# Splitting the row maxima into three bf16 parts moves from the vector engine to GpSimd in both attention passes

A Trainium2 kernel in raw Bass, reviewed for correctness before it was run.

## The reference

~~~python
import numpy as np
import jax
import jax.numpy as jnp
def _softmax(x, axis=-1):
    return jax.nn.softmax(x, axis=axis)
def _gelu(x):
    return jax.nn.gelu(x, approximate=True)
def _silu(x):
    return jax.nn.silu(x)
def _sigmoid(x):
    return jax.nn.sigmoid(x)
def _layernorm(x, axis=-1, eps=1e-05):
    m = jnp.mean(x, axis=axis, keepdims=True)
    v = jnp.var(x, axis=axis, keepdims=True)
    return (x - m) / jnp.sqrt(v + eps)
def _scatter_add(tgt, idx, src, axis=0):
    return tgt.at[idx].add(src)
def _segment_sum(src, seg, n):
    return jax.ops.segment_sum(src, seg, n)
kernel_name = 'mk_hybrid_d1_jaxref_r8_9e6b59'
def setup_inputs(seed: int=0):
    np.random.seed(seed)
    _w = jnp.asarray
    def _L0_attn_a_setup():
        import jax, jax.numpy as jnp
        import numpy as np
        NUM_HEADS = 16
        ROPE_BASE = 10000.0
        QK_GAIN_INIT = 12.0
        EPS = 1e-06
        ROPE_MASK = jnp.asarray(np.tile([1.0, 0.0], NUM_HEADS // 2), dtype=jnp.float32)
        def _rope_cos_sin(seqlen, head_dim, dtype):
            half = head_dim // 2
            inv_freq = ROPE_BASE ** (-jnp.arange(0, half, dtype=jnp.float32) / half)
            theta = jnp.arange(seqlen, dtype=jnp.float32)[:, None] * inv_freq[None, :]
            return (jnp.cos(theta).astype(dtype), jnp.sin(theta).astype(dtype))
        def _apply_rope(t, cos, sin):
            d2 = t.shape[-1] // 2
            t1, t2 = (t[..., :d2], t[..., d2:])
            c = cos[None, :, None, :]
            s = sin[None, :, None, :]
            return jnp.concatenate([t1 * c - t2 * s, t1 * s + t2 * c], axis=-1)
        def _unit_norm(t):
            return t * jax.lax.rsqrt(jnp.sum(t * t, axis=-1, keepdims=True) + EPS)
        key = jax.random.key(seed)
        k0, k1, k2 = jax.random.split(key, 3)
        B, S, Dm = (2, 256, 256)
        x = jax.random.normal(k0, (B, S, Dm), dtype=jnp.float32)
        w_qkv = jax.random.normal(k1, (Dm, 3 * Dm), dtype=jnp.float32) * Dm ** (-0.5)
        w_out = jax.random.normal(k2, (Dm, Dm), dtype=jnp.float32) * Dm ** (-0.5)
        q_gain = jnp.full((NUM_HEADS,), QK_GAIN_INIT, dtype=jnp.float32)
        return {'x': x, 'w_qkv': w_qkv, 'w_out': w_out, 'q_gain': q_gain}
    _L0_attn_a_in = _L0_attn_a_setup()
    def _L0_attn_b_setup():
        import jax, jax.numpy as jnp
        import numpy as np
        B, SQ, H = (2, 256, 256)
        NH = 16
        HN = H // NH
        key = jax.random.key(seed)
        ks = jax.random.split(key, 6)
        query = jax.random.normal(ks[0], (B, SQ, H), dtype=jnp.float32)
        k_in = jax.random.normal(ks[1], (B, SQ, H), dtype=jnp.float32)
        v_in = jax.random.normal(ks[2], (B, SQ, H), dtype=jnp.float32)
        Wqkv = jax.random.normal(ks[3], (3 * H, H), dtype=jnp.float32) * (1.0 / np.sqrt(H))
        Wproj = jax.random.normal(ks[4], (H, H), dtype=jnp.float32) * (1.0 / np.sqrt(H))
        bproj = jnp.zeros((H,), dtype=jnp.float32)
        return {'query': query, 'key': k_in, 'value': v_in, 'Wqkv': Wqkv, 'Wproj': Wproj, 'bproj': bproj}
    _L0_attn_b_in = _L0_attn_b_setup()
    def _L0_ffn_setup():
        import jax, jax.numpy as jnp
        import numpy as np
        B, T, D = (2, 128, 256)
        E, F, K = (64, 64, 4)
        S, HS = (2, 64 * 4)
        key = jax.random.key(seed)
        ks = jax.random.split(key, 9)
        s = 0.02
        f32 = jnp.float32
        return {'x': jax.random.normal(ks[0], (B, T, D), f32), 'router_w': jax.random.normal(ks[1], (D, E), f32) * s, 'router_bias': jnp.zeros((E,), f32), 'wg': jax.random.normal(ks[2], (E, D, F), f32) * s, 'wu': jax.random.normal(ks[3], (E, D, F), f32) * s, 'wd': jax.random.normal(ks[4], (E, F, D), f32) * s, 'swg': jax.random.normal(ks[5], (S, D, HS), f32) * s, 'swu': jax.random.normal(ks[6], (S, D, HS), f32) * s, 'swd': jax.random.normal(ks[7], (S, HS, D), f32) * s}
    _L0_ffn_in = _L0_ffn_setup()
    _d = {'L0_attn_a_x': _L0_attn_a_in['x'], 'L0_attn_a_w_qkv': _L0_attn_a_in['w_qkv'], 'L0_attn_a_w_out': _L0_attn_a_in['w_out'], 'L0_attn_a_q_gain': _L0_attn_a_in['q_gain'], 'L0_attn_b_key': _L0_attn_b_in['key'], 'L0_attn_b_value': _L0_attn_b_in['value'], 'L0_attn_b_Wqkv': _L0_attn_b_in['Wqkv'], 'L0_attn_b_Wproj': _L0_attn_b_in['Wproj'], 'L0_attn_b_bproj': _L0_attn_b_in['bproj'], 'L0_ffn_router_w': _L0_ffn_in['router_w'], 'L0_ffn_router_bias': _L0_ffn_in['router_bias'], 'L0_ffn_wg': _L0_ffn_in['wg'], 'L0_ffn_wu': _L0_ffn_in['wu'], 'L0_ffn_wd': _L0_ffn_in['wd'], 'L0_ffn_swg': _L0_ffn_in['swg'], 'L0_ffn_swu': _L0_ffn_in['swu'], 'L0_ffn_swd': _L0_ffn_in['swd']}
    _x0 = _d['L0_attn_a_x']
    _d['L0_attn_a_x'] = jax.random.normal(jax.random.fold_in(jax.random.key(seed), 1), (8, 256, 256), dtype=_x0.dtype)
    del _x0
    return _d
def reference(L0_attn_a_x, L0_attn_a_w_qkv, L0_attn_a_w_out, L0_attn_a_q_gain, L0_attn_b_key, L0_attn_b_value, L0_attn_b_Wqkv, L0_attn_b_Wproj, L0_attn_b_bproj, L0_ffn_router_w, L0_ffn_router_bias, L0_ffn_wg, L0_ffn_wu, L0_ffn_wd, L0_ffn_swg, L0_ffn_swu, L0_ffn_swd):
    def _L0_attn_a_ref(x, w_qkv, w_out, q_gain):
        import jax, jax.numpy as jnp
        import numpy as np
        NUM_HEADS = 16
        ROPE_BASE = 10000.0
        QK_GAIN_INIT = 12.0
        EPS = 1e-06
        ROPE_MASK = jnp.asarray(np.tile([1.0, 0.0], NUM_HEADS // 2), dtype=jnp.float32)
        def _rope_cos_sin(seqlen, head_dim, dtype):
            half = head_dim // 2
            inv_freq = ROPE_BASE ** (-jnp.arange(0, half, dtype=jnp.float32) / half)
            theta = jnp.arange(seqlen, dtype=jnp.float32)[:, None] * inv_freq[None, :]
            return (jnp.cos(theta).astype(dtype), jnp.sin(theta).astype(dtype))
        def _apply_rope(t, cos, sin):
            d2 = t.shape[-1] // 2
            t1, t2 = (t[..., :d2], t[..., d2:])
            c = cos[None, :, None, :]
            s = sin[None, :, None, :]
            return jnp.concatenate([t1 * c - t2 * s, t1 * s + t2 * c], axis=-1)
        def _unit_norm(t):
            return t * jax.lax.rsqrt(jnp.sum(t * t, axis=-1, keepdims=True) + EPS)
        B, S, Dm = x.shape
        H = NUM_HEADS
        D = Dm // H
        qkv = (x @ w_qkv).reshape(B, S, 3, H, D)
        q, k, v = (qkv[:, :, 0], qkv[:, :, 1], qkv[:, :, 2])
        q = _unit_norm(q)
        k = _unit_norm(k)
        cos, sin = _rope_cos_sin(S, D, x.dtype)
        m = ROPE_MASK[None, None, :, None]
        q = m * _apply_rope(q, cos, sin) + (1.0 - m) * q
        k = m * _apply_rope(k, cos, sin) + (1.0 - m) * k
        logits = jnp.einsum('bshd,bthd->bhst', q, k) * q_gain[None, :, None, None]
        causal = jnp.tril(jnp.ones((S, S), dtype=bool))
        logits = jnp.where(causal[None, None], logits, jnp.finfo(logits.dtype).min)
        attn = jax.nn.softmax(logits, axis=-1)
        y = jnp.einsum('bhst,bthd->bshd', attn, v).reshape(B, S, Dm)
        return y @ w_out
    def _L0_attn_b_ref(query, key, value, Wqkv, Wproj, bproj):
        import jax, jax.numpy as jnp
        import numpy as np
        B, SQ, H = (2, 256, 256)
        NH = 16
        HN = H // NH
        b, sq, h = query.shape
        nh, hn = (NH, HN)
        norm = 1.0 / jnp.sqrt(jnp.asarray(hn, query.dtype))
        x = jnp.transpose(query, (1, 0, 2)).reshape(sq * b, h)
        mixed = x @ Wqkv.T
        mixed = mixed.reshape(sq, b, nh, 3, hn)
        q = mixed[..., 0, :]
        k = mixed[..., 1, :]
        v = mixed[..., 2, :]
        q = q.reshape(sq, b * nh, hn).transpose(1, 0, 2)
        k = k.reshape(sq, b * nh, hn).transpose(1, 0, 2)
        v = v.reshape(sq, b * nh, hn).transpose(1, 0, 2)
        attn = jnp.einsum('gqd,gkd->gqk', q, k) * norm
        attn = jax.nn.softmax(attn, axis=-1)
        ctx = jnp.einsum('gqk,gkd->gqd', attn, v)
        ctx = ctx.reshape(nh, b, sq, hn)
        ctx = jnp.transpose(ctx, (2, 1, 0, 3)).reshape(sq * b, h)
        out = ctx @ Wproj.T + bproj
        out = out.reshape(sq, b, h)
        return jnp.transpose(out, (1, 0, 2))
    def _L0_ffn_ref(x, router_w, router_bias, wg, wu, wd, swg, swu, swd):
        import jax, jax.numpy as jnp
        import numpy as np
        B, T, D = (2, 128, 256)
        E, F, K = (64, 64, 4)
        S, HS = (2, 64 * 4)
        b, t, d = x.shape
        flat = x.reshape(b * t, d)
        n = flat.shape[0]
        logits = flat @ router_w
        scores = jax.nn.softmax(logits, axis=-1)
        _, topk_idx = jax.lax.top_k(logits + router_bias, K)
        topk_scores = jnp.take_along_axis(scores, topk_idx, axis=-1)
        topk_scores = topk_scores / topk_scores.sum(axis=-1, keepdims=True)
        comb = jnp.zeros((n, E), dtype=flat.dtype).at[jnp.arange(n)[:, None], topk_idx].set(topk_scores)
        g = jax.nn.silu(jnp.einsum('nd,edf->nef', flat, wg))
        u = jnp.einsum('nd,edf->nef', flat, wu)
        routed = jnp.einsum('ne,nef,efd->nd', comb, g * u, wd)
        sg = jax.nn.silu(jnp.einsum('nd,sdh->nsh', flat, swg))
        su = jnp.einsum('nd,sdh->nsh', flat, swu)
        shared = jnp.einsum('nsh,shd->nd', sg * su, swd)
        return (routed + shared).reshape(b, t, d)
    x = L0_attn_a_x
    x = x + _L0_attn_a_ref(_layernorm(x, axis=-1), L0_attn_a_w_qkv, L0_attn_a_w_out, L0_attn_a_q_gain)
    x = x + _L0_ffn_ref(_layernorm(x, axis=-1), L0_ffn_router_w, L0_ffn_router_bias, L0_ffn_wg, L0_ffn_wu, L0_ffn_wd, L0_ffn_swg, L0_ffn_swu, L0_ffn_swd)
    x = x + _L0_attn_b_ref(_layernorm(x, axis=-1), L0_attn_b_key, L0_attn_b_value, L0_attn_b_Wqkv, L0_attn_b_Wproj, L0_attn_b_bproj)
    x = x + _L0_ffn_ref(_layernorm(x, axis=-1), L0_ffn_router_w, L0_ffn_router_bias, L0_ffn_wg, L0_ffn_wu, L0_ffn_wd, L0_ffn_swg, L0_ffn_swu, L0_ffn_swd)
    return x
_drawn_inputs = setup_inputs
def setup_inputs(seed=0):
    import zlib
    import numpy as np
    out = dict(_drawn_inputs(seed))
    spreads = {'L0_attn_a_q_gain': (12.0, 0.2),
     'L0_attn_b_bproj': (0.0, 0.1),
     'L0_ffn_router_bias': (0.0, 0.8)}
    factors = {'L0_ffn_router_w': 8.0, 'L0_ffn_wg': 7.804, 'L0_ffn_wu': 7.742, 'L0_ffn_wd': 7.718}
    for name, (base, spread) in spreads.items():
        noise = np.random.default_rng([zlib.crc32(name.encode()), seed]).standard_normal(out[name].shape)
        drawn = base * np.exp(spread * noise) if base else spread * noise
        out[name] = jnp.asarray(drawn.astype(out[name].dtype))
    for name, factor in factors.items():
        out[name] = (out[name] * factor).astype(out[name].dtype)
    return out
~~~

## The kernel before

This version passed the check below.

Parts that the change does not touch are left out, as marked.

~~~python
from contextlib import ExitStack
import numpy as np
import concourse.bass as bass
from concourse import mybir
F32 = mybir.dt.float32
BF16 = mybir.dt.bfloat16
I32 = mybir.dt.int32
U32 = mybir.dt.uint32
ALU = mybir.AluOpType
ACT = mybir.ActivationFunctionType
AX = mybir.AxisListType
P = 128
B, S, D = 8, 256, 256
NT = B * S // P
TB = S // P
GT = 4
GROUPS = NT // GT
KC = D // P
H, HD = 16, 16
VW = 32
E, FF, K = 64, 64, 4
SH = 512
SC = SH // P
TERMS = [(0, 0), (0, 1), (1, 0), (1, 1), (0, 2), (2, 0)]
KR = len(TERMS) * HD
KM = KR + 24
NTILE = B * S * K // P + E
SLOTS = NTILE * P
EPS_LN, EPS_UNIT = 1e-5, 1e-6
GRING = 2 * TB * K
PAIRS = NTILE // 2
FIXED = PAIRS // 2
RING, XRING, YRING, FRING, GROUP = 4, 8, 4, 20, 4
FSLOTS, FGROUPS = FRING // GROUP, FIXED // GROUP
EMPTY = E + 128 * E
EARLY = 6
# ... lines 37 to 53 left out
def build(nc, t):
    with ExitStack() as ctx:
        def sb(name, shape, dt=F32):
            return ctx.enter_context(nc.sbuf_tensor(name, shape, dt))
        def signal(name, per_run=0):
            return Signal(ctx.enter_context(nc.semaphore(name)), per_run)
        X = sb("X", [P, NT, D])
# ... lines 61 to 76 left out
        hot = sb("hot", [P, H])
        mparts = sb("mparts", [P, 2, TB, 24], BF16)
        negmax = sb("negmax", [P, 2, S], BF16)
        rotm = sb("rotm", [P, P])
# ... lines 81 to 134 left out
        ytb = [arena[:, 1024 + 512 * i:1536 + 512 * i] for i in range(2)]
        mx = tmp[:, 8704:8736].rearrange("p (t h) -> p t h", h=H)
        hide = sb("hide", [P, 2 * P], BF16)
        masked = sb("masked", [P, 2, 3 * P], BF16)
        rs = tmp[:, 8752:8760]
        rem = tmp[:, 8760:8776]
        nmx = [sb(f"nmx{i}", [P, GT])[:, :] for i in range(2)]
        place_prod = spill[:, 0:1024]
# ... lines 143 to 179 left out
        ps = [ctx.enter_context(nc.psum_tensor(f"ps{i}", [P, 512], F32)) for i in range(8)]
# ... lines 181 to 195 left out
        vb_ready, vpad = signal("vb_ready", 8), signal("vpad", 1)
        s1_done, mx_ready, mT_done = signal("s1_done", 128), signal("mx_ready", 128), signal("mT_done", 16)
        hi_ready, rem_ready, mid_ready, lo_ready = (signal(n, 16) for n in ("hi_ready", "rem_ready", "mid_ready", "lo_ready"))
        hide_ready = signal("hide_ready")
        neg_out, neg_spread = signal("neg_out", 16), signal("neg_spread", 16)
# ... lines 201 to 226 left out
        FIRST = ("ident", "wqk0", "wv0")
        SECOND = ("gain", "headsum", "headsel", "rotm", "cs")
        CONSTS = [(cload, "cload"), (ident[:, :], "ident"), (rotm[:, :], "rotm"), (headsum[:, :], "headsum"), (headsel, "headsel"),
# ... lines 230 to 234 left out
        LATER = 16 * (len(CONSTS) - len(FIRST) - len(SECOND) - 1)
# ... lines 236 to 362 left out
            sp.wait_ge(stored.sem, 16 * NT // TB)
        @block.gpsimd
        def _(pool):
            pool.memset(mhalf[:, :], -0.5).then_inc(vpad.sem, 1)
            pool.wait_ge(vpad.sem, 1)
            def pause():
                pauses[0] += 1
                pool.memset(pause_at[:, :], 0.0).then_inc(paused.sem, 1)
                pool.wait_ge(paused.sem, pauses[0])
            for r in range(2):
                def mark_heads(i):
                    pool.tensor_copy(ks[i][KR:KM, :, :], hot[KR:KM, :].rearrange("p (h o) -> p h o", o=1).broadcast_to([KM - KR, H, S])
                                     ).then_inc(hot_ready.sem, 1)
                def root_quarter(q):
                    tiles = slice(4 * q, 4 * q + 4)
                    pool.wait_ge(*ve_ready(r, q + 1))
                    pool.tensor_tensor(rstd[:, tiles], ve[:, tiles], mhalf[:, tiles], ALU.pow).then_inc(rstd_ready.sem, 1)
                if r == 0:
                    root_quarter(0)
                    root_quarter(1)
                    pool.wait_ge(cload_in.sem, 16 * 7)
                    pool.tensor_copy(cb[:, :], cload).then_inc(cast_done.sem, 1)
                    pool.wait_ge(cast_done.sem, 1)
                    mark_heads(0)
                    pool.wait_ge(*hot_ready(r, 1))
                    root_quarter(2)
                    root_quarter(3)
                pool.wait_ge(*v_out(r, 8))
                pool.wait_ge(*p3_ready(r, B))
                for i in range(3):
                    pool.memset(vb[i][:, :, :, HD:HD + 1], 1.0)
                    pool.memset(vb[i][:, :, :, HD + 1:VW], 0.0).then_inc(vpad.sem, 1)
                pool.wait_ge(vpad.sem, 1 + 3 * (r + 1))
                def copy_v(b):
                    if b >= 2:
                        pool.wait_ge(*neg_spread(r, b * 2 - 2))
                    if b >= 3:
                        pool.wait_ge(*pv_done(r, (b - 2) * 4))
                    pool.tensor_copy(vb[b % 3][:, :, :, 0:HD], v_all[:, b * TB:(b + 1) * TB, :, :]).then_inc(vb_ready.sem, 1)
                def spread_maxima(b, q):
                    pool.wait_ge(*neg_out(r, b * 2 + q + 1))
                    pool.wait_ge(*vb_ready(r, min(b + 2, B)))
                    pool.tensor_copy(qs[b % 3][KR:KM, 8 * q:8 * q + 8, :],
                                     negmax[KR:KM, q:q + 1, :].broadcast_to([KM - KR, 8, S])).then_inc(neg_spread.sem, 1)
                def normal_rows(b):
                    tiles, nth = slice(b * TB, b * TB + TB), (4 if r == 0 else 0) + b + 1
                    pool.wait_ge(*ve_ready(r, nth))
                    pool.tensor_tensor(rstd[:, tiles], ve[:, tiles], mhalf[:, tiles], ALU.pow).then_inc(rstd_ready.sem, 1)
                    pool.wait_ge(*rstd_ready(r, nth))
                    for i in range(b * TB, b * TB + TB):
                        pool.tensor_scalar(xn_all[:, i, :], X[:, i, :], mv[:, i, 0:1], rstd[:, i:i + 1],
                                           ALU.subtract, ALU.mult).then_inc(rp_ready.sem, 1)
                    pool.wait_ge(*rp_ready(r, b * TB + TB))
                copy_v(0)
                copy_v(1)
                for s in range(B + 1):
                    if s >= 1:
                        spread_maxima(s - 1, 1)
                        if s + 1 < B:
                            copy_v(s + 1)
                    if s < B:
                        spread_maxima(s, 0)
                    if s < B and r == 1:
                        xb = X[:, s * TB:s * TB + TB, :]
                        pool.wait_ge(*neg_spread(r, 2 * s + 1))
                        pool.tensor_tensor(xb, xb, bproj[:, :].rearrange("p (a d) -> p a d", a=1).broadcast_to([P, TB, D]),
                                           ALU.add).then_inc(bias_added.sem, 1)
                        pool.wait_ge(bias_added.sem, s + 1)
                    if s == 0:
                        for i in range(2):
                            pool.wait_ge(*parts_stored[i](r, 128 * B // 2))
                    if s >= 2 and r == 0:
                        pool.wait_ge(*neg_spread(r, min(2 * s + 1, 2 * B)))
                        normal_rows(s - 2)
                pool.wait_ge(*neg_spread(r, 2 * B))
                if r == 1:
                    for b in range(B):
                        normal_rows(b)
                pool.wait_ge(zeroed.sem, 16 * B)
                for i in range(NT):
                    if r == 0 and i == TB:
                        normal_rows(B - 1)
                    if i % 4 == 0:
                        pool.wait_ge(*slot_ready(r, i // 4 + 1))
                    for k in range(K):
                        pool.indirect_dma_start(xd[:, :], bass.IndirectOffsetOnAxis(ap=slot[:, i, k:k + 1], axis=0),
                                                xn_all[:, i, :], None).then_inc(scattered.sem, 16)
                        pause()
                def load_rows(s):
                    i = s % XRING
                    if s % 2 == 0:
                        pool.dma_start(xpair[i], rows_of(xd, s)).then_inc(xd_in[i].sem, 16)
                    else:
                        pv = pool.value_load(te[0:1, over_pair(s // 2):over_pair(s // 2) + 1], min_val=0, max_val=EMPTY)
                        pool.dma_start(xpair[i], rows_of(xd, s), cond=(pv & 127) < E).then_inc(xd_in[i].sem, 16)
                def store_over(s):
                    pv = pool.value_load(te[0:1, over_pair(s // 2):over_pair(s // 2) + 1], min_val=0, max_val=EMPTY)
                    pool.wait_ge(*ya_ready(r, s + 1))
                    pool.wait_ge(*yv_ready(r, s + 1))
                    pool.dma_start(rows_of(yd, s), ypair[s % YRING], cond=(pv & 127) < E).then_inc(y_out[s % YRING].sem, 16)
                pool.wait_ge(*te_ready(r, 1))
                pool.wait_ge(*scattered(r, 16 * NT * K))
                pool.wait_ge(y_zeroed.sem, 16 * B)
                for s in range(XRING):
                    load_rows(s)
                for s in range(PAIRS):
                    if s + XRING < PAIRS:
                        pool.wait_ge(*eT_done(r, s + 1))
                        load_rows(s + XRING)
                    if s >= 3 and s % 2 == 0:
                        store_over(s - 3)
                store_over(PAIRS - 3)
                store_over(PAIRS - 1)
# ... lines 476 to 487 left out
        def _(pe):
# ... lines 489 to 506 left out
            for r in range(2):
                if r == 1:
                    barrier(pe, "pe")
                def scores(b, h):
                    i, n = b % 3, b * H + h
                    if h == 0:
                        pe.wait_ge(*stack_in[i](r, 16 * len(TERMS) * 2 * (b // 3 + 1)))
                    pe.wait_ge(*mx_ready(r, n - 2))
                    bank = score_bank(n)
                    for tt in range(TB):
# ... lines 517 to 645 left out
                def turn_maxima(b, q):
                    pe.wait_ge(*lo_ready(r, b * 2 + q + 1))
                    pe.wait_ge(*neg_out(r, b * 2 + q))
                    if r == 0 and q == 0:
                        pe.wait_ge(x_added.sem, max(b - 1, 0))
                    for tt in range(TB):
                        mm = pe.matmul(ps[7][KR:KM, tt * P:(tt + 1) * P], mparts[:, q, tt, :], identb, start=True, stop=True)
                    mm.then_inc(mT_done.sem, 1)
                def turn_normal(b):
                    pe.wait_ge(*rp_ready(r, b * TB + TB))
# ... lines 656 to 686 left out
                for s in range(B + 2):
                    first, second, third = s < B, 1 <= s <= B, s >= 2
                    for h in range(H + 1):
# ... lines 690 to 709 left out
                        if s == B and h == 0 and r == 0:
                            pe.wait_ge(*mx_ready(r, B * H))
                            turn_normal(0)
                            turn_normal(1)
# ... lines 714 to 854 left out
        def _(act):
# ... lines 856 to 866 left out
            for r in range(2):
# ... lines 868 to 950 left out
                def take_maxima(b, q):
                    act.wait_ge(*mT_done(r, b * 2 + q + 1))
                    act.wait_ge(*neg_spread(r, b * 2 + q - 1))
                    copy(negmax[KR:KM, q, :], ps[7][KR:KM, 0:S]).then_inc(neg_out.sem, 1)
# ... lines 955 to 1059 left out
        def _(dve):
# ... lines 1061 to 1082 left out
            def normalise(b, done):
                for tt in range(TB):
                    at = bass.ds(b * TB + tt, 1)
                    dve.tensor_scalar(xn[:, tt, :], X[:, at, :].rearrange("p a d -> p (a d)"),
                                      mv[:, at, 0:1].rearrange("p a o -> p (a o)"), rstd[:, at],
                                      ALU.subtract, ALU.mult).then_inc(done.sem, 1)
            def combine(run, b, i, terms=range(TB * K)):
                for m in terms:
# ... lines 1091 to 1104 left out
                dve.wait_ge(bstat_done.sem, (b + 1) * TB)
                settle()
                for tt in range(TB):
                    dve.bn_aggr(bmv[:, tt, :], bstats[:, tt, :]).then_inc(baggr_done.sem, 1)
                dve.wait_ge(baggr_done.sem, (b + 1) * TB)
                settle()
                dve.wait_ge(bsd_ready.sem, b)
                dve.tensor_scalar(bve[:, :], bmv[:, :, 1], EPS_LN, None, ALU.add).then_inc(bve_ready.sem, 1)
            def batch_scale(b):
                dve.wait_ge(bsd_ready.sem, b + 1)
                dve.wait_ge(*xn_ready(1, b * TB))
                dve.reciprocal(brstd[:, :], bsd[:, :]).then_inc(brstd_ready.sem, 1)
                dve.wait_ge(brstd_ready.sem, 2 * b + 1)
                settle()
                dve.scalar_tensor_tensor(out=bshift[:, :], in0=bmv[:, :, 0], scalar=-1.0, in1=brstd[:, :],
                                         op0=ALU.mult, op1=ALU.mult).then_inc(brstd_ready.sem, 1)
            def split_rest(b):
                dve.wait_ge(*p1_ready(1, b + 1))
                dve.wait_ge(*p2_ready(1, b))
                dve.wait_ge(*p3_ready(1, b))
                dve.tensor_tensor(res, qr[b % 2], pt[b % 2][:, 0, :], ALU.subtract).then_inc(res_ready.sem, 1)
            def split_last(b):
                dve.wait_ge(*p2_ready(1, b + 1))
                dve.tensor_tensor(pt[b % 2][:, 2, :], res, pt[b % 2][:, 1, :], ALU.subtract).then_inc(p3_ready.sem, 1)
            def late_gate(run, b, half):
                dve.wait_ge(*sth_ready(run, 2 * b + half + 1))
                dve.scalar_tensor_tensor(out=late_th[half], in0=late_th[half], scalar=1.0, in1=ps[4][:, :],
                                         op0=ALU.add, op1=ALU.mult).then_inc(sga_ready.sem, 1)
                dve.wait_ge(*sga_ready(run, 2 * b + half + 1))
                settle()
                dve.scalar_tensor_tensor(out=late_g[(b - EARLY) % 2][:, 2 * half:2 * half + 2, :].rearrange("p c n -> p (c n)"),
                                         in0=late_th[half], scalar=0.5, in1=ps[5][:, :],
                                         op0=ALU.mult, op1=ALU.mult).then_inc(sg_ready.sem, 1)
            def late_add(run, b):
                dve.wait_ge(*sd_done(run, b + 1))
                xb = X[:, b * TB:b * TB + TB, :]
                dve.tensor_tensor(xb, xb, ps[6][:, :].rearrange("p (t d) -> p t d", t=TB), ALU.add).then_inc(sx_added.sem, 1)
                dve.wait_ge(*sx_added(run, b + 1))
            for r in range(2):
                if r == 1:
                    barrier(dve, "dve")
                def maximum(b, h):
                    bank = score_bank(b * H + h)
                    dve.wait_ge(*s1_done(r, b * H + h + 1))
                    if causal(r):
                        dve.wait_ge(*mx_ready(r, b * H + h - 1))
                        for tt in range(TB):
                            ins = dve.tensor_tensor_reduce(masked[:, h % 2, tt * P:tt * P + tt * P + P], bank[:, tt * P:tt * P + tt * P + P],
                                                           hide[:, P - tt * P:2 * P], -1.0, 3.0e38, ALU.add, ALU.min, mx[:, tt, h:h + 1])
                    else:
                        ins = dve.tensor_reduce(mx[:, 0:TB, h], bank[:, :].rearrange("p (t n) -> p t n", t=TB), AX.X, ALU.max, negate=True)
                    ins.then_inc(mx_ready.sem, 1)
                def project_step(s, i, has):
                    if has[0]:
                        dve.wait_ge(*xT_done(r, s))
                        if isinstance(s, int) and s in (0, 2):
                            dve.wait_ge(*rstd_ready(r, s // 2 + 1))
                        normalise(s, xn_ready)
                    if isinstance(s, int) and s == 0:
                        quarter_stats(1)
                    if isinstance(s, int) and s == 1:
                        quarter_stats(2)
                        quarter_stats(3)
                    if isinstance(s, int) and s == 3:
                        dve.wait_ge(cast_done.sem, 1)
                        dve.memset(hide[:, 0:P], 0.0).then_inc(hide_ready.sem, 1)
                        dve.tensor_copy(hide[:, P:2 * P], mask_s).then_inc(hide_ready.sem, 1)
                        dve.wait_ge(hide_ready.sem, 2)
                    if has[2]:
                        roped = qf[i].rearrange("p (a n) -> p a n", a=2)[:, :, 0:S]
                        cos = cs[:, 0:1, :].broadcast_to([P, 2, S])
                        sin = cs[:, 1:2, :].broadcast_to([P, 2, S])
                        rt2 = rt.rearrange("p (a n) -> p a n", a=2)
                        dve.wait_ge(rot_done.sem, s - 1)
                        dve.tensor_tensor(rt2, ps[6][:, :].rearrange("p (a n) -> p a n", a=2), sin, ALU.mult).then_inc(rope_ready.sem, 1)
                        dve.tensor_tensor(roped, roped, cos, ALU.mult).then_inc(rope_ready.sem, 1)
                        dve.wait_ge(rope_ready.sem, (s - 1) * 2)
                        dve.tensor_tensor(roped, roped, rt2, ALU.add).then_inc(qf_ready.sem, 1)
                        if isinstance(s, int) and s == B + 1:
                            maximum(0, 2)
                            maximum(0, 3)
                    if has[1]:
                        dve.wait_ge(nrm_ready.sem, s)
                        dve.wait_ge(spread_done.sem, s - 1)
                        dve.reciprocal(rinv, nrm).then_inc(rinv_ready.sem, 1)
                    if has[2]:
                        n = s - 2
                        src, part = qf[i], pt[i]
                        dve.wait_ge(*p1_ready(r, n + 1))
                        dve.wait_ge(*p2_ready(r, n))
                        dve.wait_ge(*p3_ready(r, n))
                        dve.tensor_tensor(res, src, part[:, 0, :], ALU.subtract).then_inc(res_ready.sem, 1)
                        if isinstance(s, int) and s == B + 1:
                            maximum(0, 4)
                        dve.wait_ge(*p2_ready(r, n + 1))
                        dve.tensor_tensor(part[:, 2, :], res, part[:, 1, :], ALU.subtract).then_inc(p3_ready.sem, 1)
                    if has[1]:
                        raw, q = qr[1 - i], qf[1 - i]
# ... lines 1203 to 1213 left out
                if r == 0:
                    pipeline(dve, B, 2, 2, project_step)
                else:
                    late_gate(0, EARLY, 0)
                    for b in range(B):
                        combine(0, b, b % 2, range(0, 6))
                        if b >= 2:
                            split_rest(b - 2)
                        if b == 0:
                            late_gate(0, EARLY, 1)
                        if b == 1:
                            late_add(0, EARLY)
                        if b in (3, 4):
                            late_gate(0, EARLY + 1, b - 3)
                        if b == 5:
                            late_add(0, EARLY + 1)
                        combine(0, b, b % 2, range(6, TB * K))
                        batch_norm(b)
                        batch_scale(b)
                        if b >= 2:
                            split_last(b - 2)
                    split_rest(B - 2)
                    maximum(0, 0)
                    maximum(0, 1)
                    split_last(B - 2)
                    split_rest(B - 1)
                    maximum(0, 2)
                    maximum(0, 3)
                    split_last(B - 1)
                early_maxima = 5 if r == 0 else 4
                def group(b, g):
                    if g == 0 and r == 0:
                        dve.wait_ge(yT_done.sem, b)
                    dve.wait_ge(*oT_done(r, b * 4 + g + 1))
                    o4 = ps[6][:, 0:2 * P].rearrange("p (t j w) -> p t j w", t=TB, j=4)
                    rs3 = rs.rearrange("p (t j o) -> p t j o", t=TB, o=1)
                    dve.reciprocal(rs3, o4[:, :, :, HD:HD + 1]).then_inc(rs_ready.sem, 1)
                    dve.wait_ge(*rs_ready(r, b * 4 + g + 1))
                    if r == 0:
                        y4 = yrow.rearrange("p (t g j d) -> p t g j d", t=TB, g=4, j=4)[:, :, g, :, :]
                    else:
                        y4 = y_all.rearrange("p (b t) d -> p t b d", t=TB)[
                            :, :, (4 * g) % B:(4 * g) % B + 4, b * (2 * HD) + HD * (g // 2):b * (2 * HD) + HD * (g // 2) + HD]
                    dve.tensor_tensor(y4, o4[:, :, :, 0:HD], rs3.broadcast_to([P, TB, 4, HD]), ALU.mult).then_inc(y_ready.sem, 1)
                def split_maxima(b, q):
                    n = b * 2 + q
                    m = mx[:, 0:TB, 8 * q:8 * q + 8]
                    left = rem.rearrange("p (t h) -> p t h", t=TB)
                    hi, mid, lo = (mparts[:, q, :, 8 * k:8 * k + 8] for k in range(3))
                    dve.wait_ge(*mx_ready(r, b * H + 8 * q + 8))
                    dve.wait_ge(*mT_done(r, n - 1))
                    dve.tensor_copy(hi, m).then_inc(hi_ready.sem, 1)
                    dve.wait_ge(*hi_ready(r, n + 1))
                    dve.tensor_tensor(left, m, hi, ALU.subtract).then_inc(rem_ready.sem, 1)
                    dve.wait_ge(*rem_ready(r, n + 1))
                    dve.tensor_copy(mid, left).then_inc(mid_ready.sem, 1)
                    dve.wait_ge(*mid_ready(r, n + 1))
                    dve.tensor_tensor(lo, left, mid, ALU.subtract).then_inc(lo_ready.sem, 1)
                def add_out(s, added, out):
                    b = s - 1
                    xb = X[:, bass.ds(b * TB, TB), :]
                    dve.tensor_tensor(xb, xb, out[:, :].rearrange("p (t d) -> p t d", t=TB), ALU.add).then_inc(added.sem, 1)
                    dve.wait_ge(added.sem, s)
                    settle()
                    for tt in range(TB):
                        dve.bn_stats(stats[:, bass.ds(b * TB + tt, 1), :].rearrange("p a o -> p (a o)"),
                                     X[:, bass.ds(b * TB + tt, 1), :].rearrange("p a d -> p (a d)")).then_inc(stat_a.sem, 1)
                    variance(r, b)
                def clear_ranks():
                    dve.memset(cum[0], 0.0).then_inc(cum0.sem, 1)
                    dve.memset(one64, 1.0).then_inc(cum0.sem, 1)
                    dve.memset(limit, float(P)).then_inc(cum0.sem, 1)
                    dve.memset(tiles[1], 0.0).then_inc(cum0.sem, 1)
                    dve.tensor_scalar(old_at, iot[:, :], float(P), None, ALU.mult).then_inc(cum0.sem, 1)
                    dve.wait_ge(cum0.sem, 5 * r + 5)
                    if r == 0:
                        dve.tensor_copy(iotb[:, :], iot[:, :]).then_inc(topk.sem, 1)
                def pick(g):
                    c0 = 1 + 11 * (g + r * GROUPS)
                    lg = ps[5][:, 0:GT * E].rearrange("p (t e) -> p t e", t=GT)
                    ohg = oh[:, g * GT:g * GT + GT, :, :]
                    m = msk[g % 2].rearrange("p (t e) -> p t e", t=GT)
                    dve.wait_ge(*lg_done(r, g + 1))
                    dve.tensor_tensor(lb.rearrange("p (t e) -> p t e", t=GT), lg,
                                      rb[:, :].rearrange("p (a e) -> p a e", a=1).broadcast_to([P, GT, E]), ALU.add).then_inc(topk.sem, 1)
                    dve.wait_ge(*ex_ready(r, g - 1))
                    dve.tensor_reduce(nmx[g % 2], lg, AX.X, ALU.max, negate=True).then_inc(nmx_ready.sem, 1)
                    dve.wait_ge(topk.sem, c0 + 1)
                    for a in range(GT):
                        dve.max(m8[:, 8 * a:8 * a + 8], lb[:, a * E:(a + 1) * E]).then_inc(topk.sem, 1)
                    dve.wait_ge(topk.sem, c0 + 1 + GT)
                    for a in range(GT):
                        dve.max_index(i8[:, 8 * a:8 * a + 8], m8[:, 8 * a:8 * a + 8], lb[:, a * E:(a + 1) * E]).then_inc(topk.sem, 1)
                    dve.wait_ge(topk.sem, c0 + 1 + 2 * GT)
                    picked = i8.rearrange("p (t k) -> p t k", t=GT)[:, :, 0:K]
                    dve.tensor_copy(idxb.rearrange("p (t k) -> p t k", t=GT), picked).then_inc(topk.sem, 1)
                    dve.wait_ge(topk.sem, c0 + 10)
                    dve.tensor_tensor(ohg.rearrange("p t k e -> p (t k) e"),
                                      iotb[:, :].rearrange("p (a e) -> p a e", a=1).broadcast_to([P, GT * K, E]),
                                      idxb.rearrange("p (a o) -> p a o", o=1).broadcast_to([P, GT * K, E]),
                                      ALU.is_equal).then_inc(topk.sem, 1)
                    dve.wait_ge(topk.sem, c0 + 11)
# ... lines 1316 to 1327 left out
                    dve.tensor_tensor(cum[(g + 1) % 2], cumh, msum[:, E:2 * E], ALU.add).then_inc(cum_ready.sem, 1)
                d = [0]
                def link(ins):
                    d[0] += 1
                    ins.then_inc(disp.sem, 1)
                    dve.wait_ge(disp.sem, disp_base[0] + d[0])
                def place(g):
                    now, was = tiles[g % 2], tiles[(g + 1) % 2]
                    end = ends[g % 2]
                    over = lambda table: table.rearrange("p (a e) -> p a e", a=1).broadcast_to([P, GT, E])
                    rank = rank_bank(r, g)[:, 0:GT * E].rearrange("p (i e) -> p i e", i=GT)
                    dve.wait_ge(*rank_done(r, g + 1))
                    link(dve.tensor_scalar(cnt_i, rank_bank(r, g)[:, GT * E:GT * E + E], float(P - 1), None, ALU.add))
                    dve.tensor_tensor(far, rank, over(limit), ALU.is_ge)
                    link(dve.tensor_single_scalar(cnt_i, cnt_i, 7, ALU.arith_shift_right))
                    dve.tensor_tensor(slotmap, rank, over(old_at), ALU.add).then_inc(rank_out.sem, 1)
                    link(dve.tensor_copy(ntf, cnt_i))
                    link(dve.tensor_scalar(now, ntf, -1.0, 0.0, ALU.add, ALU.max))
                    link(dve.tensor_tensor(grown, now, was, ALU.subtract))
                    link(dve.tensor_tensor_scan(end, one64, grown, 0.0 if g == 0 else ends[(g + 1) % 2][:, E - 1:E], ALU.mult, ALU.add))
                    link(dve.tensor_tensor(new_at, end, now, ALU.subtract))
                    link(dve.tensor_scalar(new_at, new_at, float(P), float((E - 1) * P), ALU.mult, ALU.add))
                    link(dve.tensor_tensor(moved, new_at, old_at, ALU.subtract))
                    link(dve.tensor_tensor(far, far, over(moved), ALU.mult))
                    dve.wait_ge(*rank_out(r, g + 1))
                    link(dve.tensor_tensor(slotmap, slotmap, far, ALU.add))
                    for a in range(GT):
                        ins = dve.tensor_tensor(place_prod[:, a * 256:(a + 1) * 256].rearrange("p (k e) -> p k e", k=K), oh[:, g * GT + a, :, :],
                                                slotmap[:, a:a + 1, :].broadcast_to([P, K, E]), ALU.mult)
                    link(ins)
                    link(dve.tensor_reduce(slotf, place_prod.rearrange("p (a e) -> p a e", e=E), AX.X, ALU.add))
                    dve.tensor_copy(slot[:, 4 * g:4 * g + 4, :].rearrange("p i k -> p (i k)"), slotf).then_inc(slot_ready.sem, 1)
                    link(dve.scalar_tensor_tensor(out=grown, in0=grown, scalar=0.0, in1=moved, op0=ALU.is_gt, op1=ALU.mult))
                    dve.tensor_scalar(limit, now, float(P), float(P), ALU.mult, ALU.add)
                    link(dve.tensor_tensor(old_at, old_at, grown, ALU.add))
                    link(dve.tensor_scalar(cmp, end, jcol[:, 0:1], None, ALU.is_le))
                    link(dve.tensor_reduce(owner[:, g:g + 1], cmp, AX.X, ALU.add))
                    dve.wait_ge(*slot_ready(r, g + 1))
                for s in range(B + 2):
                    first, second, third = s < B, 1 <= s <= B, s >= 2
                    for h in range(H):
                        if first:
                            if s * H + h >= early_maxima:
                                maximum(s, h)
                            if h % 8 == 7:
                                split_maxima(s, h // 8)
                        if third and h == 0:
                            group(s - 2, 2)
                        if third and h == 4:
                            group(s - 2, 3)
                        if s == B and h == 4 and r == 0:
                            clear_ranks()
                            pick(0)
                        if s == B + 1 and h == 4 and r == 0:
                            place(0)
                        if second and h in (8, 12):
                            group(s - 1, h // 4 - 2)
                        if third and h == 9 and r == 0:
                            dve.wait_ge(op_done.sem, s - 1)
                            add_out(s - 1, x_added, ps[7])
                if r == 1:
                    dve.wait_ge(bias_added.sem, B)
                    for b in range(B + 1):
                        if b < B:
                            dve.wait_ge(op1_done.sem, b + 1)
                            xb = X[:, b * TB:b * TB + TB, :]
                            dve.tensor_tensor(xb, xb, ps[6 + b % 2][:, :].rearrange("p (t d) -> p t d", t=TB), ALU.add).then_inc(x1_added.sem, 1)
                        if b >= 1:
                            dve.wait_ge(x1_added.sem, b)
                            for i in range((b - 1) * TB, b * TB):
                                dve.bn_stats(stats[:, i, :], X[:, i, :]).then_inc(stat_a.sem, 1)
                            variance(r, b - 1)
                def name_tiles():
                    link(dve.scalar_tensor_tensor(out=owner[:, 0:3], in0=owner[:, 0:3], scalar=float(E), in1=owner[:, 0:3],
                                                  op0=ALU.is_lt, op1=ALU.mult))
                    dve.tensor_reduce(tef, owner, AX.X, ALU.add).then_inc(tef_ready.sem, 1)
                def share_tiles():
                    dve.wait_ge(*teT_done(r, 1))
                    link(dve.tensor_copy(duo, ps[6][0:1, 3 * P:4 * P]))
                    two = duo.rearrange("p (m t) -> p m t", t=2)
                    link(dve.scalar_tensor_tensor(out=two[:, :, 0], in0=two[:, :, 1], scalar=128.0, in1=two[:, :, 0], op0=ALU.mult, op1=ALU.add))
                    dve.tensor_copy(te[:, :], two[:, :, 0]).then_inc(te_ready.sem, 1)
                def gates(b):
                    c0 = b * 4 + r * (4 * B)
                    ohb = oh[:, b * TB:b * TB + TB, :, :].rearrange("p t k e -> p (t k) e")
                    pr = prod[:, 0:TB * K * E]
                    for tt in range(TB):
                        ins = dve.tensor_tensor(pr[:, tt * K * E:(tt + 1) * K * E].rearrange("p (k e) -> p k e", k=K), ohb[:, tt * K:(tt + 1) * K, :],
                                                ex[:, b * TB + tt:b * TB + tt + 1, :].broadcast_to([P, K, E]), ALU.mult)
                    ins.then_inc(gate.sem, 1)
# ... lines 1418 to 1504 left out
EVEN_FIRST = list(range(0, H, 2)) + list(range(1, H, 2))
def constants():
# ... lines 1507 to 1528 left out
    return dict(cload=cload, ident=eye, rotm=rotm, cs=cs, headsum=headsum, headsel=headsel,
                iot=np.tile(np.arange(E, dtype=np.float32), (P, 1)), jcol=np.arange(P, dtype=np.float32)[:, None])
def chunked(w):
    return w.reshape(-1, P, w.shape[1]).transpose(1, 0, 2)
def layout(v):
# ... lines 1534 to 1543 left out
    a["bproj"] = np.tile(g["L0_attn_b_bproj"], (P, 1))
    a["rw"], a["rb"] = chunked(g["L0_ffn_router_w"]), np.tile(g["L0_ffn_router_bias"], (P, 1))
# ... lines 1546 to 1552 left out
def kernel(**inputs):
# ... lines 1554 to 1557 left out
    t = {k[3:]: nc.dram_tensor(k, a.shape, F32, kind="ExternalInput").ap() for k, a in arrays.items()}
    t["out"] = nc.dram_tensor("out", (B, S, D), F32, kind="ExternalOutput").ap()
    t["parts"] = nc.dram_tensor("parts", (B, 3, 2 * D, S), BF16, kind="Internal").ap()
    t["xd"] = nc.dram_tensor("xd", (SLOTS, D), F32, kind="Internal").ap()
    t["yd"] = nc.dram_tensor("yd", (SLOTS, D), F32, kind="Internal").ap()
# ... lines 1563 to 1566 left out
~~~

## The change

The vector engine is the busy engine in the attention loop, and splitting each half-batch of row maxima into three bf16 parts costs it four small dependent instructions with waits between them. The change runs that split on GpSimd, placed among its existing `spread_maxima`, `copy_v` and bias work. The vector engine only has to know that the old maxima were consumed before it overwrites a half of `mx`, so `maximum` gains one wait on `rem_ready` at heads 0 and 8 of every batch after the first.

~~~diff
--- before.py
+++ after.py
@@ -403,8 +403,22 @@
                     pool.wait_ge(*neg_out(r, b * 2 + q + 1))
                     pool.wait_ge(*vb_ready(r, min(b + 2, B)))
                     pool.tensor_copy(qs[b % 3][KR:KM, 8 * q:8 * q + 8, :],
                                      negmax[KR:KM, q:q + 1, :].broadcast_to([KM - KR, 8, S])).then_inc(neg_spread.sem, 1)
+                def split_maxima(b, q):
+                    n = b * 2 + q
+                    m = mx[:, 0:TB, 8 * q:8 * q + 8]
+                    left = rem.rearrange("p (t h) -> p t h", t=TB)
+                    hi, mid, lo = (mparts[:, q, :, 8 * k:8 * k + 8] for k in range(3))
+                    pool.wait_ge(*mx_ready(r, b * H + 8 * q + 8))
+                    pool.wait_ge(*mT_done(r, n - 1))
+                    pool.tensor_copy(hi, m).then_inc(hi_ready.sem, 1)
+                    pool.wait_ge(*hi_ready(r, n + 1))
+                    pool.tensor_tensor(left, m, hi, ALU.subtract).then_inc(rem_ready.sem, 1)
+                    pool.wait_ge(*rem_ready(r, n + 1))
+                    pool.tensor_copy(mid, left).then_inc(mid_ready.sem, 1)
+                    pool.wait_ge(*mid_ready(r, n + 1))
+                    pool.tensor_tensor(lo, left, mid, ALU.subtract).then_inc(lo_ready.sem, 1)
                 def normal_rows(b):
                     tiles, nth = slice(b * TB, b * TB + TB), (4 if r == 0 else 0) + b + 1
                     pool.wait_ge(*ve_ready(r, nth))
                     pool.tensor_tensor(rstd[:, tiles], ve[:, tiles], mhalf[:, tiles], ALU.pow).then_inc(rstd_ready.sem, 1)
@@ -420,15 +434,18 @@
                         spread_maxima(s - 1, 1)
                         if s + 1 < B:
                             copy_v(s + 1)
                     if s < B:
+                        split_maxima(s, 0)
                         spread_maxima(s, 0)
                     if s < B and r == 1:
                         xb = X[:, s * TB:s * TB + TB, :]
                         pool.wait_ge(*neg_spread(r, 2 * s + 1))
                         pool.tensor_tensor(xb, xb, bproj[:, :].rearrange("p (a d) -> p a d", a=1).broadcast_to([P, TB, D]),
                                            ALU.add).then_inc(bias_added.sem, 1)
                         pool.wait_ge(bias_added.sem, s + 1)
+                    if s < B:
+                        split_maxima(s, 1)
                     if s == 0:
                         for i in range(2):
                             pool.wait_ge(*parts_stored[i](r, 128 * B // 2))
                     if s >= 2 and r == 0:
@@ -1145,8 +1162,10 @@
                     barrier(dve, "dve")
                 def maximum(b, h):
                     bank = score_bank(b * H + h)
                     dve.wait_ge(*s1_done(r, b * H + h + 1))
+                    if b and h % 8 == 0:
+                        dve.wait_ge(*rem_ready(r, 2 * b - 1 + h // 8))
                     if causal(r):
                         dve.wait_ge(*mx_ready(r, b * H + h - 1))
                         for tt in range(TB):
                             ins = dve.tensor_tensor_reduce(masked[:, h % 2, tt * P:tt * P + tt * P + P], bank[:, tt * P:tt * P + tt * P + P],
@@ -1254,22 +1273,8 @@
                     else:
                         y4 = y_all.rearrange("p (b t) d -> p t b d", t=TB)[
                             :, :, (4 * g) % B:(4 * g) % B + 4, b * (2 * HD) + HD * (g // 2):b * (2 * HD) + HD * (g // 2) + HD]
                     dve.tensor_tensor(y4, o4[:, :, :, 0:HD], rs3.broadcast_to([P, TB, 4, HD]), ALU.mult).then_inc(y_ready.sem, 1)
-                def split_maxima(b, q):
-                    n = b * 2 + q
-                    m = mx[:, 0:TB, 8 * q:8 * q + 8]
-                    left = rem.rearrange("p (t h) -> p t h", t=TB)
-                    hi, mid, lo = (mparts[:, q, :, 8 * k:8 * k + 8] for k in range(3))
-                    dve.wait_ge(*mx_ready(r, b * H + 8 * q + 8))
-                    dve.wait_ge(*mT_done(r, n - 1))
-                    dve.tensor_copy(hi, m).then_inc(hi_ready.sem, 1)
-                    dve.wait_ge(*hi_ready(r, n + 1))
-                    dve.tensor_tensor(left, m, hi, ALU.subtract).then_inc(rem_ready.sem, 1)
-                    dve.wait_ge(*rem_ready(r, n + 1))
-                    dve.tensor_copy(mid, left).then_inc(mid_ready.sem, 1)
-                    dve.wait_ge(*mid_ready(r, n + 1))
-                    dve.tensor_tensor(lo, left, mid, ALU.subtract).then_inc(lo_ready.sem, 1)
                 def add_out(s, added, out):
                     b = s - 1
                     xb = X[:, bass.ds(b * TB, TB), :]
                     dve.tensor_tensor(xb, xb, out[:, :].rearrange("p (t d) -> p t d", t=TB), ALU.add).then_inc(added.sem, 1)
@@ -1368,10 +1373,8 @@
                     for h in range(H):
                         if first:
                             if s * H + h >= early_maxima:
                                 maximum(s, h)
-                            if h % 8 == 7:
-                                split_maxima(s, h // 8)
                         if third and h == 0:
                             group(s - 2, 2)
                         if third and h == 4:
                             group(s - 2, 3)
~~~

## The check

The check is the build for the chip, then a run in the instruction-level simulator with its race detector on. The run must end, and the outputs must be finite and agree with the reference within bounds. The ways it can end:

A. it passes
B. a data race: two accesses to the same memory (SBUF, PSUM or DRAM) that nothing orders, a PSUM bank conflict among them
C. a semaphore race: a wait that different increments can meet, or an increment or clear that is not ordered with a wait and can change what the wait sees
D. deadlock or hang: instructions wait on each other for ever, whether the build finds the cycle, the simulator stops, or the run times out
E. NaN or inf turns up in an output or on the way
F. wrong values: finite, but they differ from the reference by more than the check allows
G. a read of memory that was never written or still holds another tile's data, or an access out of bounds
H. the build refuses the kernel: no space, an operand or instruction that the hardware rules do not allow, or a check of the builder such as low-precision accumulation
I. the chip stops the program with an error

## The review, before the run

**`mx`, now written by one engine and read by another.** DVE writes `mx[:, tt, h]`. Pool reads `mx[:, 0:TB, 8*q:8*q+8]` after `pool.wait_ge(*mx_ready(r, b * H + 8 * q + 8))`, which is the last head of that half. In the causal branch only the second reduction increments, but PE's `mx_ready(r, n - 2)` wait already relies on that increment covering both.

The reverse direction is `dve.wait_ge(*rem_ready(r, 2 * b - 1 + h // 8))`.
- At (b,0) it must cover split (b-1,0), index 2b-2, count 2b-1. The formula gives 2b-1.
- At (b,8) it must cover index 2b-1, count 2b. The formula gives 2b.

`rem` is the last reader of `mx`, and it waits for `hi`, so both reads are covered. Heads 1..7 and 9..15 follow in DVE order. Batch 0 of run 1 has no such wait. However, run 0's last split reaches PE through `lo_ready`, and batch 7's PV results reach DVE through `oT_done`, before DVE gets there.

**`mparts`.** Pool writes half q at index n, and PE's previous read of that half is index n-2. `mT_done(r, n - 1)` covers it, across runs too: run 1 with n=0 needs 15 and n=1 needs 16. PE waits `lo_ready(n+1)`, and `lo` follows `mid`, `rem` and `hi` through waits.

**`rem`.** Pool is now its only user here. Each read after write inside the split has a completion wait. Between two splits Pool runs a `spread_maxima` whose `neg_out` wait implies the earlier `lo` finished, so reuse is ordered. `rs` (8752:8760) and `rem` (8760:8776) are disjoint.

**Ordering DVE may have lost.** DVE no longer waits `mT_done`. `s1_done` still gives it a later point of PE's program at every head. PE used to learn DVE's progress from `lo_ready`. It now learns it through `mx_ready` and Pool, and DVE issued nothing between the two points.

**Deadlock, step s.** Pool's order is `spread(s-1,1)`, `copy_v(s+1)`, `split(s,0)`, `spread(s,0)`, bias in run 1, `split(s,1)`, then `normal_rows(s-2)` in run 0.
- `copy_v(s+1)` needs `pv_done((s-1)*4)`, the last group of batch s-2. DVE consumes it at h=4 of step s, and PE can run only to about h=7 while DVE sits there. It therefore precedes `turn_maxima(s,0)`.
- `turn_maxima(s,0)` in run 0 needs `x_added` s-1, produced at DVE (s,9). DVE reaches that after its (s,8) wait for split (s-1,1), which needs `spread(s-1,0)`, hence turn (s-1,0) and `x_added` s-2 from DVE (s-1,9). The chain goes strictly backwards.
- `normal_rows(s-2)` needs `ve_ready` from DVE (s,9). DVE has passed it, because `split(s,1)` already needed head 15. The next DVE waits, `rem_ready` 2s+1 and 2s+2, were both met before `normal_rows`.
- At s=0, `split(0,1)` stands before the `parts_stored` wait, so that wait cannot hold it.

**Counts.** `hi/rem/mid/lo_ready` get 16 increments per run from Pool alone, matching `signal(n, 16)`. `mx_ready` stays at 128 per run.

**Legality and numerics.** All operands are SBUF and start at partition 0, and the shapes are [128,2,8]. Pool already casts with `tensor_copy`. The Trainium skill's GPSIMD Engine Reference forbids PSUM operands, and there are none. It also says consecutive Pool instructions need a wait where one reads partitions another core wrote. Here each core keeps its own partitions and waits exist anyway. The three-part split has the same arithmetic.

**Least trusted place.** `mx` and `rem` live in `tmp`, whose other views are mostly omitted. At step B, h=4, run 0, DVE runs `clear_ranks()` and `pick(0)`, formerly after its own last split. If a scratch view there overlapped `mx` or `rem`, only PE's order (turn (7,1) before the batch-6 group-3 transpose) would separate it from Pool's last split. `rs`, in the same small block, is still live then, so an overlap is unlikely. The omitted PE and ACT placements of the turns and takes are the other unseen part.

Chances: A 86, B 6, C 1, D 4, E 0.5, F 1, G 0.5, H 1, I 0.

Forecast: A

## The result

The version failed with a data race.

~~~text
RaceCondition: Serialization hazard (Pool instruction with Q7 core 0 reading SBUF partitions 96-111 then Pool instruction with Q7 core 6 reading SBUF partitions 96-111): the earlier instruction is Pool instruction #25 and engine Pool is only synchronized with Pool instructions through #24 when the current instruction issues; two Q7 cores both reading, or both writing, the same 16 SBUF partitions at the same time can corrupt data and hang the Pool engine (seen on trn2 hardware). Make the Pool engine wait for the earlier instruction's completion before it issues the current one.
Earlier instruction:
I-4656 :  PL TensorCopy wait:S[vb_ready]>=2 out=[dt.bfloat16@arena_set+2359296:[[24576, 24], [1, 2048]]] in=[dt.bfloat16@negmax_set+49152:[[512, 24], [0, 8], [1, 256]]]  update:S[neg_spread]++1
Current instruction:
I-4659 :  PL TensorCopy wait:S[mT_done]>=0 out=[dt.bfloat16@mparts_set+48:[[96, 128], [24, 2], [1, 8]]] in=[dt.float32@tmp_set+8712:[[8800, 128], [16, 2], [1, 8]]]  update:S[hi_ready]++1
~~~

## The repair

A later version passed the same check. Against the failing version:

~~~diff
--- before.py
+++ after.py
@@ -403,18 +403,19 @@
                     pool.wait_ge(*neg_out(r, b * 2 + q + 1))
                     pool.wait_ge(*vb_ready(r, min(b + 2, B)))
                     pool.tensor_copy(qs[b % 3][KR:KM, 8 * q:8 * q + 8, :],
                                      negmax[KR:KM, q:q + 1, :].broadcast_to([KM - KR, 8, S])).then_inc(neg_spread.sem, 1)
                 def split_maxima(b, q):
                     n = b * 2 + q
                     m = mx[:, 0:TB, 8 * q:8 * q + 8]
                     left = rem.rearrange("p (t h) -> p t h", t=TB)
                     hi, mid, lo = (mparts[:, q, :, 8 * k:8 * k + 8] for k in range(3))
+                    pool.wait_ge(*neg_spread(r, n))
                     pool.wait_ge(*mx_ready(r, b * H + 8 * q + 8))
                     pool.wait_ge(*mT_done(r, n - 1))
                     pool.tensor_copy(hi, m).then_inc(hi_ready.sem, 1)
                     pool.wait_ge(*hi_ready(r, n + 1))
                     pool.tensor_tensor(left, m, hi, ALU.subtract).then_inc(rem_ready.sem, 1)
                     pool.wait_ge(*rem_ready(r, n + 1))
                     pool.tensor_copy(mid, left).then_inc(mid_ready.sem, 1)
                     pool.wait_ge(*mid_ready(r, n + 1))
                     pool.tensor_tensor(lo, left, mid, ALU.subtract).then_inc(lo_ready.sem, 1)
~~~

## Why

The fault is a missing wait on Pool between `spread_maxima(s, 0)` and the first copy of `split_maxima(s, 1)`. The two share no bytes. They clash because both read the same partitions through different Q7 cores.

The message fixes the trip.

- The earlier copy reads `negmax_set+49152:[[512, 24], ...]`. A `negmax` row is 2 × 256 = 512 elements, so it starts at partition 49152 / 512 = 96, which is `KR`. It covers 24 partitions, up to `KM` = 120, with `q` = 0.
- Its `S[vb_ready]>=2` is `min(b + 2, B)` with b = 0 in run 0. It is `spread_maxima(0, 0)`.
- The current copy writes `mparts_set+48`. An `mparts` half is 2 × 24 = 48 elements, so q = 1. It reads `tmp` at 8712 = 8704 + 8, which is again q = 1.
- Its `S[mT_done]>=0` is `n - 1` with n = 1. It is the `hi` copy of `split_maxima(0, 1)`, over all 128 partitions.

By the message, the 24-partition copy that starts at 96 has Q7 core 0 reading partitions 96-111. The 128-partition copy has core 6 reading the same sixteen. In run 0, Pool reaches the second with only `mx_ready(r, 16)` and `mT_done(r, 0)` as waits. The second is met from the start. The first follows DVE's maximum of head 15 and did not order the spread's completion: the tool found Pool synchronised only through #24, and the spread is #25.

The old code never met this. In its order, every full-width Pool instruction that could follow a spread had a wait on `neg_spread` first:

- `copy_v(s + 1)`: `pool.wait_ge(*neg_spread(r, b * 2 - 2))`, which is 2s;
- the bias add: `neg_spread(r, 2 * s + 1)`;
- `normal_rows`: `neg_spread(r, min(2 * s + 1, 2 * B))`;
- the end of the loop: `neg_spread(r, 2 * B)`.

The new splits entered that sequence without one.

The code has the same gap at other places, not run. In run 0, `split_maxima(s, 1)` directly follows `spread_maxima(s, 0)` at every other s too. In run 1 the bias add's wait stands between them. At s = 7 there is no `copy_v`, since s + 1 = B, so `split_maxima(7, 0)` directly follows `spread_maxima(6, 1)` in both runs. Omitted PE and ACT lines might order some of these indirectly.

The repair is one line, `pool.wait_ge(*neg_spread(r, n))`. Before split n = 2b + q, Pool has issued exactly n spreads in that run: 2b before (b, 0) and 2b + 1 before (b, 1). The wait therefore demands completion of the latest spread, which is the order the message asks for. It is a cure, not a way to quiet the check. It repeats an existing wait before (s, 0) for s from 1 to 6, and before (s, 1) in run 1. It cannot deadlock, because it waits only for instructions that Pool has already issued. Nothing else was changed, and that version passed.

The opposite order, from a split to the next spread, was already safe. `neg_out(b * 2 + q + 1)` follows `mT_done`, which follows `lo_ready`.

The evidence does not settle how Pool assigns cores to instructions that start at other partitions. It shows the start at 96 and the full-width case only.

## On a chip

By the tool message, yes: it says that two Q7 cores both reading the same 16 partitions "can corrupt data and hang the Pool engine (seen on trn2 hardware)". The Trainium skill's GPSIMD Engine Reference supports the overlap, since a core starts the next Pool instruction without waiting for the others, but its warning covers reading what another core wrote, not two reads. Whether the two copies would really overlap in time in this kernel is not shown.

## The review in hindsight

The review came to a neighbouring rule, the one for reads of what another core wrote, and dismissed it in one sentence: "Here each core keeps its own partitions and waits exist anyway." The first half took the ownership rule, core k on partitions 16k to 16k+15, to hold beside an instruction that starts at partition `KR` = 96 and has 24 rows. The page it cited names no exception, but the tool message shows one. The second half was true inside a split and between a split and the next spread. It was never checked from a spread to the next split.

The deadlock paragraph even wrote out Pool's order, with `spread(s,0)` followed in run 0 by `split(s,1)`. Looking there for a `neg_spread` wait would have found none.

The printed code held a hint. `copy_v`, the bias add and `normal_rows` each wait on `neg_spread`, though the printed operands of the bias add and `normal_rows` name neither `negmax` nor `qs` (where `xn_all` lies is not printed). A Pool engine waiting for its own earlier instruction, with no data visibly shared, asks for an explanation before a new instruction is put in between. The buffer and count checks were sound, but the buffer checks went by shared bytes, which this hazard does not need.

"Least trusted place" pointed at a possible overlap of scratch views in `tmp`, which had no part in the failure. B was given 6.

## What to carry to other kernels

When work moves to GpSimd, list Pool's instructions in order with the start partition and row count of each. Where an instruction that starts at an offset and a full-width one follow each other, directly or with others between, require a wait on the earlier one's completion before the later one, even if both only read and share no bytes. A wait on the same engine's own semaphore that no data dependence explains may be guarding this, so new instructions placed in the sequence need it too.
